# A change to a kernel

A Trainium2 kernel in raw Bass. Each change is traced through the code before it is run; then its result is given, and at the end why.

## The inputs

The reference program's inputs, by name, type and shape:

~~~text
x: float32 [16, 128, 128]
ctx_1024: float32 [16, 77, 128]
g_xattn: float32 [1]
g_ffn: float32 [1]
L0_xattn_Wq: float32 [128, 128]
L0_xattn_Wk: float32 [128, 128]
L0_xattn_Wv: float32 [128, 128]
L0_xattn_gru_wih: float32 [384, 128]
L0_xattn_gru_whh: float32 [384, 128]
L0_xattn_gru_bih: float32 [384]
L0_xattn_gru_bhh: float32 [384]
L0_xattn_slot_norm_w: float32 [128]
L0_xattn_input_norm_w: float32 [128]
L0_ffn_Wg: float32 [128, 8]
L0_ffn_W_in: float32 [8, 128, 512]
L0_ffn_W_out: float32 [8, 256, 128]
~~~

## The kernel

This version passes the check below. Parts that the changes do not touch are left out, as marked.

~~~python
from contextlib import ExitStack
import concourse.bass as bass
from concourse import mybir
F32 = mybir.dt.float32
BF16 = mybir.dt.bfloat16
I32 = mybir.dt.int32
ALU = mybir.AluOpType
ACT = mybir.ActivationFunctionType
AX = mybir.AxisListType
P = 128
D = 128
K = 128
NUM_ITERS = 3
LN_EPS = 1e-5
# ... lines 15 to 17 left out
GB = 4
GN = GB * K
TOPK = 2
def flamingo_block(nc, x, ctx_in, g_xattn, g_ffn, Wq, Wk, Wv, wih, whh, bih, bhh, slot_w, input_w, Wg, W_in, W_out,
                   out):
    B, _, _ = x.shape
    M = ctx_in.shape[1]
    E = Wg.shape[1]
    F = W_out.shape[1]
    G = B // GB
    NS = G * NUM_ITERS
    CAP = -(-TOPK * B * K * 5 // (4 * E))
    CH = CAP // P
    WIN = 2 * CAP
# ... lines 32 to 38 left out
    NCT = [6, 5, 5]
# ... lines 40 to 42 left out
    with ExitStack() as st:
        def sb(name, shape, dt=F32):
            return st.enter_context(nc.sbuf_tensor(name, shape, dt))
# ... lines 46 to 48 left out
        windows = nc.dram_tensor("windows", [E * WIN, ROW], F32, kind="Internal").ap()
        x_tok = sb("x_tok", [P, B, D])
        ctx_tok = sb("ctx_tok", [M, B, D])
        wq_sb = sb("wq_sb", [P, D])
        wk_sb = sb("wk_sb", [P, D])
        wv_sb = sb("wv_sb", [P, D])
        wih_sb = sb("wih_sb", [P, 3, D])
        whh_sb = sb("whh_sb", [P, 3, D])
        wg_sb = sb("wg_sb", [P, E])
        prow = sb("prow", [8, D])
        gts = sb("gts", [P, 2])
        tg = sb("tg", [P, 2])
        win_w = sb("win_w", [P, 2, 2 * F])
        wout_w = sb("wout_w", [P, 2, FC, D])
        ident = sb("ident", [P, P])
# ... lines 64 to 70 left out
        cols = sb("cols", [P, 8])
        hcols = sb("hcols", [P, 6])
        rzb = sb("rzb", [P, 2])
        wvT = sb("wvT", [P, D])
        mT = sb("mT", [P, D])
# ... lines 76 to 82 stand in the diff
        cms = sb("cms", [M, B])
        rstd_c = sb("rstd_c", [M, B])
        st6 = sb("st6", [P, B, 6])
        mv0 = sb("mv0", [P, B, 2])
        vi0 = sb("vi0", [P, B])
# ... lines 88 to 93 stand in the diff
        ssum = sb("ssum", [P, GB])
        sjunk = sb("sjunk", [P, GB, D])
        sms = sb("sms", [P, GB])
        scores = sb("scores", [P, GB, M])
# ... lines 98 to 111 left out
        cand = sb("cand", [P, GN])
        diff = sb("diff", [P, GN])
        gdiff = sb("gdiff", [P, GN])
# ... lines 115 to 123 stand in the diff
        osum = sb("osum", [P, TOPK * E])
        before = sb("before", [P, G + 1, TOPK * E], BF16)
        earg = sb("earg", [P, GB, E])
# ... lines 127 to 129 left out
        nw_i = sb("nw_i", [P, GB], I32)
        nw_y = sb("nw_y", [P, GB])
        nw_t = sb("nw_t", [P, GB])
        prod = sb("prod", [P, GB, TOPK, E])
# ... lines 134 to 156 left out
        bank = [st.enter_context(nc.psum_tensor(f"bank{i}", [P, 512], F32)) for i in range(8)]
        score_ps, turn_ps = bank[0], bank[1]
# ... lines 159 to 161 left out
        names = ("ld_rows ld_wqk ld_wv ld_whh ld_wih ld_wg ld_g consts ident_ok pre_mm pre_act pre_dve cols_ok "
                 "csq_ok csum_ok cms_ok rstdc_ok st0_ok mv0_ok ve0_ok rs0_ok sq0_ok sqe_ok rstd_ready slots0_ok "
                 "hcols_ok biases_ok tg_ok vones_ok "
# ... lines 165 to 171 stand in the diff
        S = {n: sem(n) for n in names}
        ld_share = [sem(f"ld_share{g}") for g in range(G)]
# ... lines 174 to 202 stand in the diff
            sp.wait_ge(S["consts"], 4)
            for e in range(E):
                dst = windows[e * WIN + CAP:(e + 1) * WIN, :].rearrange("(p c) r -> p (c r)", c=CH)
                sp.dma_start(dst, zeros[:]).then_inc(S["zeroed"], 16)
            for g in range(TOPK * G):
                sp.dma_start(shares[g * GN:(g + 1) * GN, :].rearrange("(p c) d -> p (c d)", c=GB),
                             zeros[:, 0:GN]).then_inc(S["prefilled"], 16)
            sp.wait_ge(S["start_ok"], 1)
            sp.wait_ge(S["scattered"], 16 * B * TOPK)
            for e in range(E):
                first = sp.value_load(start[0:1, e:e + 1], min_val=e * WIN, max_val=e * WIN + CAP)
                if e >= 2:
                    sp.wait_ge(S["winT_done"], e - 1)
                    sp.wait_ge(S["gate_ok"], e - 1)
# ... lines 217 to 219 left out
                if e >= 2:
                    sp.wait_ge(S["unit_done"], 2 * FC * (e - 1))
                    sp.dma_start(win_w[:, e % 2, :], W_in[e]).then_inc(S[f"ld_win{e % 2}"], 16)
                    sp.wait_ge(S["outB_done"], e - 1)
                    sp.dma_start(wout_w[:, e % 2], W_out[e].rearrange("(c p) h -> p c h", p=P))\
                        .then_inc(S[f"ld_wout{e % 2}"], 16)
            for k in range(2):
                sp.wait_ge(S[f"shared{k}"], 16 * CH * E // 2)
# ... lines 228 to 233 left out
            for g in range(G):
                sp.wait_ge(S["out_ready"], g + 1)
                sp.dma_start(out[g * GB:(g + 1) * GB].rearrange("b p d -> p b d"),
                             x1[:, g * GB:(g + 1) * GB, :]).then_inc(S["stored"], 16)
            sp.wait_ge(S["stored"], 16 * G)
        @block.gpsimd
        def _(pool):
            pool.memset(neg_half[:], -0.5).then_inc(S["consts"], 1)
            pool.memset(ident[:], 0.0).then_inc(S["ident_ok"], 1)
# ... lines 243 to 248 stand in the diff
                               pattern=[[1, P]], channel_multiplier=-1).then_inc(S["consts"], 1)
            pool.memset(zeros[:], 0.0).then_inc(S["consts"], 1)
# ... lines 251 to 255 left out
                      allow_small_or_imprecise_dtypes=True).then_inc(S["consts"], 1)
            pool.iota(rows_sb[:, :, TOK1], [[P, B]], base=1, channel_multiplier=1,
# ... lines 258 to 279 stand in the diff
                pool.wait_ge(S["rstd_ready"], G + s - 2)
                pool.tensor_scalar(sms[:], ssum[:], 1.0 / D, RMS_EPS, ALU.mult, ALU.add)\
                    .then_inc(S["sms_ready"], 1)
                pool.wait_ge(S["sms_ready"], s - 1)
                pool.wait_ge(S["scores_out"], s)
# ... lines 285 to 290 stand in the diff
                    pool.wait_ge(S["zeroed"], 16 * E)
                for b in range(g * GB, (g + 1) * GB):
                    for k in range(TOPK):
# ... lines 294 to 298 left out
            for e in range(E):
                pool.wait_ge(S["idx_ok"], e + 1)
                if e == 0:
                    pool.wait_ge(S["prefilled"], 16 * TOPK * G)
# ... lines 303 to 309 left out
        def _(act):
            def load_x(g):
                act.dma_start(x_tok[:, g * GB:(g + 1) * GB, :],
                              x[g * GB:(g + 1) * GB].rearrange("b p d -> p b d")).then_inc(ld_x[g], 16)
# ... lines 314 to 326 stand in the diff
                for b in range(g * GB, (g + 1) * GB):
                    act.wait_ge(ld_ctx[0 if b < CT0[1] else 1 if b < CT0[2] else 2], 16)
                    last = nc.scalar.activation(csq[:, b, :], ctx_tok[:, b, :], ACT.Square,
                                                accum_out=csum[:, b:b + 1])
                last.then_inc(S["csum_ok"], 1)
            def take(i):
                what, part, bk, who = jobs[i]
                act.wait_ge(S["pre_mm"], i + 1)
                if what == "ctxT":
                    b0, n = CT0[part], NCT[part]
                    src, dst = bank[bk][:, 0:n * M], ctxT[:, b0:b0 + n, :].rearrange("p b m -> p (b m)")
                elif what == "slots0T":
                    src = bank[bk][:]
                    dst = slotsT[:, part * GB:(part + 1) * GB, :].rearrange("p b k -> p (b k)")
                else:
                    src = bank[bk][:, 0:3 * D]
# ... lines 343 to 358 stand in the diff
                if not isinstance(s, int) or s >= 2:
                    act.wait_ge(S["upd_done"], s - 1)
# ... lines 361 to 374 left out
            def candidate(s):
                act.wait_ge(S["narg_ready"], s + 1)
                if not isinstance(s, int) or s >= 1:
                    act.wait_ge(S["state_ready"], s)
                nc.scalar.activation(cand[:], narg[:], ACT.Tanh, bias=cols[:, 2:3]).then_inc(S["cand_ready"], 1)
            def step(s, g, with_stats=True, with_next=True):
# ... lines 381 to 385 left out
                nc.scalar.activation(updT[:], bank[2][:], ACT.Copy).then_inc(S["updT_out"], 1)
# ... lines 387 to 389 left out
                if not isinstance(s, int) or s >= 1:
                    act.wait_ge(S["rhn_ok"], s)
                nc.scalar.activation(hnb[:], hn_ps[:], ACT.Identity, bias=hcols[:, 5:6], scale=0.5)\
# ... lines 393 to 413 stand in the diff
                last.then_inc(S["rows_ready"], 1)
            def route_exp(g):
# ... lines 416 to 423 stand in the diff
            nc.scalar.activation(tg[:], gts[:], ACT.Tanh).then_inc(S["tg_ok"], 1)
            for s in range(NS - 2):
                step(s, s % G, with_stats=s >= 2)
            step(NS - 2, 2, with_stats=False)
# ... lines 428 to 437 stand in the diff
                if e >= 2:
                    act.wait_ge(S["unit_done"], 2 * FC * (e - 1))
                nc.scalar.activation(winT[:, e % 2, 0:4 * P], bank[4][:], ACT.Copy)
# ... lines 441 to 457 left out
        def _(pe):
            def prepare(i):
                what, part, bk, who = jobs[i]
                for k in range(i):
                    if jobs[k][2] == bk:
                        pe.wait_ge(*taken(k))
                if what == "params":
                    pe.wait_ge(S["ld_rows"], 64)
                    nc.tensor.transpose(bank[bk][:, 0:8], prow[:], ident[0:8, 0:8])
                    pe.wait_ge(S["ld_wqk"], 32)
                    nc.tensor.matmul(bank[bk][:, 256:384], wk_sb[:], wq_sb[:], start=True, stop=True)
                    pe.wait_ge(S["ld_wv"], 16)
                    last = nc.tensor.transpose(bank[bk][:, 128:256], wv_sb[:], ident[:])
                elif what == "ctxT":
                    pe.wait_ge(S["ident_ok"], 2)
                    pe.wait_ge(ld_ctx[part], 16)
                    for n in range(NCT[part]):
                        last = nc.tensor.transpose(bank[bk][:, n * M:(n + 1) * M], ctx_tok[:, CT0[part] + n, :],
                                                   ident[0:M, 0:M])
                elif what == "slots0T":
                    pe.wait_ge(S["slots0_ok"], part + 1)
# ... lines 479 to 484 stand in the diff
                    b0, n = CT0[part], NCT[part]
                    last = nc.tensor.matmul(bank[bk][:, 0:n * M], mT[:],
                                            ctxT[:, b0:b0 + n, :].rearrange("p b m -> p (b m)"),
                                            start=True, stop=True)
                elif what == "v":
                    pe.wait_ge(*taken(job("params", 0)))
                    last_b = part * GB + GB - 1
                    pe.wait_ge(*taken(job("ctxT", 0 if last_b < CT0[1] else 1 if last_b < CT0[2] else 2)))
                    for j in range(GB):
                        last = nc.tensor.matmul(bank[bk][0:M, j * D:(j + 1) * D], ctxT[:, part * GB + j, :], wvT[:],
                                                start=True, stop=True)
                else:
                    pe.wait_ge(S["ld_" + what[:3]], 16)
                    w = {"whhT": whh_sb, "wihT": wih_sb}[what]
                    for c in range(3):
                        last = nc.tensor.transpose(bank[bk][:, c * D:(c + 1) * D], w[:, c, :], ident[:])
                last.then_inc(S["pre_mm"], 1)
            def score(s, g):
                if not isinstance(s, int) or s >= 1:
                    pe.wait_ge(S["scores_out"], s)
                if not isinstance(s, int) or s >= G:
# ... lines 506 to 512 stand in the diff
                pe.wait_ge(S["scores_out"], s + 1)
                if stats_before is not None:
# ... lines 515 to 518 left out
            def turn_state(s, g):
                pe.wait_ge(S["state_ready"], s + 1)
                for j in range(GB):
                    last = nc.tensor.transpose(turn_ps[:, j * D:(j + 1) * D], slotsT[:, g * GB + j, :], ident[:])
                last.then_inc(S["state_turned"], 1)
# ... lines 524 to 550 left out
            def gates_x(s):
                pe.wait_ge(S["updT_out"], s + 1)
                nc.tensor.matmul(hr_ps[:], wihT[:, 0, :], updT[:], start=False, stop=True).then_inc(S["r_gate"], 1)
                nc.tensor.matmul(hz_ps[:], wihT[:, 1, :], updT[:], start=False, stop=True).then_inc(S["z_gate"], 1)
# ... lines 555 to 580 stand in the diff
                for j in range(1, GB):
                    for k in range(j, GB):
                        nc.tensor.matmul(o[:, k * W:(k + 1) * W], ones_b[:], now[:, (j - 1) * W:j * W],
                                         start=False, stop=False, skip_group_check=True)
# ... lines 585 to 594 stand in the diff
            def step(s, g, stats_before):
                update(s, g)
                if not isinstance(s, int) or s >= 2:
# ... lines 598 to 604 left out
            for s in range(NS - 2):
# ... lines 606 to 628 stand in the diff
            def turn_window(e):
# ... lines 630 to 672 left out
        def _(dve):
            def bc(ap, n):
                return ap.unsqueeze(ap.ndim).to_broadcast(list(ap.shape) + [n])
            nc.vector.memset(before[:, 0, :], 0.0).then_inc(S["before_ok"], 1)
            nc.vector.memset(rows_sb[:, :, D + 1:ROW], 0.0).then_inc(S["vones_ok"], 1)
            nc.vector.memset(v_one[:, :, D:D + 1], 1.0).then_inc(S["vones_ok"], 1)
            def norm_x(g):
                dve.wait_ge(ld_x[g], 16)
                for b in range(g * GB, (g + 1) * GB):
                    last = nc.vector.bn_stats(st6[:, b, :], x_tok[:, b, :])
                last.then_inc(S["st0_ok"], 1)
                dve.wait_ge(S["st0_ok"], g + 1)
                for b in range(g * GB, (g + 1) * GB):
                    last = nc.vector.bn_aggr(mv0[:, b, :], st6[:, b, :])
                last.then_inc(S["mv0_ok"], 1)
                c = slice(g * GB, (g + 1) * GB)
                dve.wait_ge(S["mv0_ok"], g + 1)
                nc.vector.tensor_scalar(ve0[:, c], mv0[:, c, 1], LN_EPS, None, ALU.add).then_inc(S["ve0_ok"], 1)
                dve.wait_ge(S["ve0_ok"], g + 1)
                nc.vector.reciprocal(vi0[:, c], ve0[:, c]).then_inc(S["sq0_ok"], 1)
                dve.wait_ge(S["sq0_ok"], 2 * g + 1)
# ... lines 694 to 703 stand in the diff
                        .then_inc(S["cols_ok"], 1)
                    nc.vector.tensor_scalar(mT[:], bank[bk][:, 256:384], cols[:, 7:8], SCALE, ALU.mult, ALU.mult)\
# ... lines 706 to 735 stand in the diff
                nc.vector.tensor_reduce(nmax_raw[:], turn_ps[0:M, :].rearrange("p (b k) -> p b k", k=K), AX.X,
# ... lines 737 to 742 left out
            def norm_probs(s, g):
                dve.wait_ge(S["exp_done"], s + 1)
                nc.vector.reciprocal(zinv[:], zsum[:]).then_inc(S["zinv_ok"], 1)
                dve.wait_ge(S["zinv_ok"], s + 1)
                nc.vector.tensor_tensor(probs[:, g % 2], probs[:, g % 2], bc(zinv[:], K), ALU.mult)\
                    .then_inc(S["probs_ready"], 1)
            def norm_update(s):
                dve.wait_ge(S["upd_done"], s + 1)
                for h in range(2):
                    src = bank[2 + h][:].rearrange("p (b w) -> p b w", w=256)[:, :, D]
# ... lines 753 to 759 left out
                for h in range(2):
                    src = bank[2 + h][:].rearrange("p (b w) -> p b w", w=256)[:, :, 0:D]
# ... lines 762 to 769 left out
            def cand_arg(s):
# ... lines 771 to 774 left out
                nc.vector.tensor_tensor(narg[:], rhn[:], xn_ps[:], ALU.add).then_inc(S["narg_ready"], 1)
            def new_state(s, g):
                state = slotsT[:, g * GB:(g + 1) * GB, :].rearrange("p b k -> p (b k)")
                dve.wait_ge(S["cand_ready"], s + 1)
                nc.vector.tensor_tensor(diff[:], state, cand[:], ALU.subtract).then_inc(S["diff_ok"], 1)
# ... lines 780 to 784 left out
                nc.vector.scalar_tensor_tensor(state, gdiff[:], 0.5, cand[:], ALU.mult, ALU.add)\
                    .then_inc(S["state_ready"], 1)
# ... lines 787 to 800 left out
            def link(ins):
                n_ft[0] += 1
                ins.then_inc(S["ft"], 1)
                dve.wait_ge(S["ft"], n_ft[0])
            def residual(g):
                c = slice(g * GB, (g + 1) * GB)
                dve.wait_ge(S["state_turned"], NS - G + g + 1)
                dve.wait_ge(S["tg_ok"], 2)
# ... lines 809 to 814 stand in the diff
                link(last)
# ... lines 816 to 856 stand in the diff
                link(nc.vector.tensor_reduce(rk, prod[:], AX.X, ALU.add))
                nc.vector.tensor_scalar(far[:], rk, float(CAP), FAR, ALU.is_ge, ALU.mult)
                nc.vector.tensor_tensor(dest_f[:, :, 0], brow[:, :, 0], rk[:, :, 0], ALU.subtract)
                link(nc.vector.scalar_tensor_tensor(dest_f[:, :, 1], rk[:, :, 1], 1.0, brow[:, :, 1], ALU.add,
                                                    ALU.add))
                nc.vector.tensor_tensor(dest[:, c, :], dest_f[:], far[:], ALU.add)
                dve.wait_ge(S["ex_ok"], g + 1)
                link(nc.vector.tensor_reduce(pz[:], ex[:], AX.X, ALU.add))
# ... lines 865 to 879 stand in the diff
            cand_arg(s - 1)
            norm_update(s)
            scale_scores(s + 1, 3)
            residual(0)
# ... lines 884 to 905 stand in the diff
            nc.vector.tensor_tensor(start[:], first_row[:], start_f[:], ALU.subtract)\
                .then_inc(S["start_ok"], 1)
            def expert_rows(e):
# ... lines 909 to 931 left out
                nc.vector.tensor_tensor(idx[:, e % 2, :], m_t[:], m_z[:], ALU.add).then_inc(S["idx_ok"], 1)
                nc.vector.scalar_tensor_tensor(m_g[:, e % 2, :], m_d[:], tg[:, 1:2], m_i[:], ALU.mult, ALU.mult)\
                    .then_inc(S["gate_ok"], 1)
            def take_out(e, h):
# ... lines 936 to 938 left out
                nc.vector.tensor_tensor(y[:, e % 2, c0:c1, :],
                                        bank[6 + h][:, 0:(c1 - c0) * D].rearrange("p (c d) -> p c d", d=D),
                                        bc(m_g[:, e % 2, c0:c1], D), ALU.mult).then_inc(S["y_ready"], 1)
            for e in range(E):
                expert_rows(e)
                for u in range(2 * FC):
# ... lines 945 to 950 left out
                    nc.vector.tensor_tensor(hid[:, e % 2, f, c0:c1], act_a[:, q % 2, 0:c1 - c0],
                                            bank[2 * (q % 2) + 1][:, 0:c1 - c0], ALU.mult).then_inc(S["hid_done"], 1)
# ... lines 953 to 981 left out
~~~

## The check

Each version is built for the chip and then run in the instruction-level simulator with its race detector on. The run must end, and the outputs must be finite and agree with the reference within bounds. A version can fail by a data race, a semaphore race, a deadlock, NaN or inf, wrong values, a read of memory that it has not written, or a refusal by the build. The simulator fills memory that was never written with NaN and refuses most reads of bytes that still belong to an earlier tile. The race detector takes semaphore waits and drains, with what follows from them, as order. Queue order serves between TensorE's matmuls and transposes, except in the row-tile case below; on another engine it does not order a compute instruction's write after an earlier compute instruction's read, whatever the distance. It also counts as data races, when nothing orders them, two engines on one PSUM bank and 32-partition quadrant, reads included; two matmuls from different row tiles of one tiling mode into one bank and quadrant; and two Pool instructions in which different Q7 cores both read or both write the same 16 partitions, the cores being counted from each operand's start partition. A wait on an engine's compute instruction covers its earlier compute instructions. Most reads of SBUF or PSUM bytes last written under another tensor's name are refused, padding included.

## Change 1, to the kernel above

~~~diff
--- before.py
+++ after.py
@@ -76,7 +76,7 @@
         wihT = sb("wihT", [P, 3, D])
         whhT = sb("whhT", [P, 3, D])
         ctxT = sb("ctxT", [P, B, M])
-        score_w = sb("score_w", [P, B, M])
+        score_w = sb("score_w", [P, B, M + E])
         v_one = sb("v_one", [M, B, D + 1])
         csq = sb("csq", [M, B, D])
         csum = sb("csum", [M, B])
@@ -88,6 +88,7 @@
         ve0 = sb("ve0", [P, B])
         rs0 = sb("rs0", [P, B])
         sq0 = sb("sq0", [P, B])
+        std0 = sb("std0", [P, B])
         slots0 = sb("slots0", [P, B, D])
         slotsT = sb("slotsT", [P, B, K])
         rstd = sb("rstd", [P, B])
@@ -115,9 +116,11 @@
         x1 = sb("x1", [P, B, D])
         rows_sb = sb("rows_sb", [P, B, ROW])
         mv1 = sb("mv1", [P, B, 2])
-        ve1 = sb("ve1", [P, GB])
+        ve1 = sb("ve1", [P, G, GB])
         rs1 = sb("rs1", [P, B])
-        rowsT = sb("rowsT", [P, GN])
+        centre = sb("centre", [P, P])
+        xw = sb("xw", [P, B, E])
+        logit = sb("logit", [P, GB, E])
         srt = sb("srt", [P, GB, E])
         who = sb("who", [P, GB, E], mybir.dt.uint32)
         oh = sb("oh", [P, 2, GB, TOPK, E], BF16)
@@ -165,7 +168,7 @@
                  "upd_done upd_out updT_done updT_out state_turned stats_sum sms_ready scores_done scores_out "
                  "scoresT_done nmaxraw_ok nmax_ready exp_done zinv_ok probs_ready asum_ok ainv_ok hn_done hn_out "
                  "r_gate z_gate n_gate r_done z_done rhn_ok narg_ready cand_ready diff_ok gdiff_ok state_ready "
-                 "x1_ready st1_ok mv1_ok ve1_ok rs1_ok rows_ready rowsT_done rowsT_out lg_done ft earg_ok ex_ok "
+                 "x1_ready st1_ok mv1_ok ve1_ok rs1_ok rows_ready lg_done logit_ok centre_ok wgc_ok std0_ok xw_ok nmr_ok ft earg_ok ex_ok "
                  "oh_ok before_ok rank_out rank_done dest_ok cnt_done start_ok zeroed prefilled scattered "
                  "win_read0 win_read1 winT_done winT_out unit_done gelu_done hid_done outA_done outB_done "
                  "moe idx_ok gate_ok y_ready shared0 shared1 sum_ok out_ready stored ld_win0 ld_win1 ld_wout0 ld_wout1 tf").split()
@@ -174,29 +177,36 @@
         ld_ctx = [sem(f"ld_ctx{c}") for c in range(3)]
         ld_x = [sem(f"ld_x{g}") for g in range(G)]
         block = st.enter_context(nc.Block())
-        jobs = [("ctxT", 0, 1, "act"), ("slots0T", 0, 4, "act"), ("params", 0, 0, "dve"), ("score_w", 0, 5, "dve"),
-                ("ctxT", 1, 2, "act"), ("ctxT", 2, 3, "act"), ("v", 0, 6, "dve"), ("slots0T", 1, 7, "act"),
-                ("whhT", 0, 4, "act"), ("wihT", 0, 5, "act"), ("v", 1, 6, "dve"), ("score_w", 1, 2, "dve"),
-                ("slots0T", 2, 3, "act"), ("v", 2, 7, "dve"), ("score_w", 2, 4, "dve"), ("v", 3, 5, "dve"),
-                ("slots0T", 3, 6, "act")]
-        FIRST = 9
+        jobs = [("ctxT", 0, 1, "act"), ("params", 0, 0, "dve"), ("slots0T", 0, 4, "act"), ("score_w", 0, 5, "dve"),
+                ("ctxT", 1, 2, "act"), ("ctxT", 2, 3, "act"), ("router", 0, 6, "dve"), ("v", 0, 7, "dve"),
+                ("slots0T", 1, 4, "act"), ("whhT", 0, 5, "act"), ("wihT", 0, 6, "act"), ("v", 1, 2, "dve"),
+                ("score_w", 1, 3, "dve"), ("slots0T", 2, 4, "act"), ("v", 2, 7, "dve"), ("score_w", 2, 5, "dve"),
+                ("v", 3, 6, "dve"), ("slots0T", 3, 4, "act")]
+        FIRST = 7
         def taken(i):
             return S["pre_" + jobs[i][3]], sum(j[3] == jobs[i][3] for j in jobs[:i + 1])
         def job(what, part):
             return [j[:2] for j in jobs].index((what, part))
         @block.sync
         def _(sp):
-            for c in range(3):
+            def load_ctx(c):
                 c0, n = CT0[c], NCT[c]
                 sp.dma_start(ctx_tok[:, c0:c0 + n, :], ctx_in[c0:c0 + n].rearrange("b m d -> m b d"))\
                     .then_inc(ld_ctx[c], 16)
-                if c == 0:
-                    sp.dma_start(wk_sb[:], Wk).then_inc(S["ld_wqk"], 16)
-                    sp.dma_start(wq_sb[:], Wq).then_inc(S["ld_wqk"], 16)
-                    sp.dma_start(wv_sb[:], Wv).then_inc(S["ld_wv"], 16)
+            load_ctx(0)
+            sp.dma_start(wk_sb[:], Wk).then_inc(S["ld_wqk"], 16)
+            sp.dma_start(wq_sb[:], Wq).then_inc(S["ld_wqk"], 16)
+            for i, v in enumerate((slot_w, input_w)):
+                sp.dma_start(prow[6 + i:7 + i, :], v.rearrange("(a p) -> a p", a=1)).then_inc(S["ld_rows"], 16)
+            sp.dma_start(wv_sb[:], Wv).then_inc(S["ld_wv"], 16)
+            sp.dma_start(wg_sb[:], Wg).then_inc(S["ld_wg"], 16)
+            load_ctx(1)
+            load_ctx(2)
             sp.dma_start(whh_sb[:], whh.rearrange("(c p) d -> p c d", p=P)).then_inc(S["ld_whh"], 16)
             sp.dma_start(wih_sb[:], wih.rearrange("(c p) d -> p c d", p=P)).then_inc(S["ld_wih"], 16)
-            sp.dma_start(wg_sb[:], Wg).then_inc(S["ld_wg"], 16)
+            for i, v in enumerate((g_xattn, g_ffn)):
+                sp.dma_start(gts[:, i:i + 1], v.rearrange("(a b) -> a b", a=1).to_broadcast([P, 1]))\
+                    .then_inc(S["ld_g"], 16)
             for e in range(2):
                 sp.dma_start(win_w[:, e, :], W_in[e]).then_inc(S[f"ld_win{e}"], 16)
                 sp.dma_start(wout_w[:, e], W_out[e].rearrange("(c p) h -> p c h", p=P)).then_inc(S[f"ld_wout{e}"], 16)
@@ -243,6 +253,8 @@
             pool.wait_ge(S["ident_ok"], 1)
             pool.affine_select(out=ident[:], in_=ident[:], compare_op=ALU.not_equal, fill=1.0, base=0,
                                pattern=[[-1, P]], channel_multiplier=1).then_inc(S["ident_ok"], 1)
+            pool.wait_ge(S["ident_ok"], 2)
+            pool.tensor_scalar(centre[:], ident[:], -1.0 / D, None, ALU.add).then_inc(S["centre_ok"], 1)
             pool.memset(ones_b[:], 1.0).then_inc(S["consts"], 1)
             pool.wait_ge(S["consts"], 2)
             pool.affine_select(out=tri[:], in_=ones_b[:], compare_op=ALU.is_gt, fill=0.0, base=0,
@@ -258,22 +270,31 @@
                       allow_small_or_imprecise_dtypes=True).then_inc(S["consts"], 1)
             def power(dst, src, n, done):
                 pool.tensor_tensor(dst, src, neg_half[0:dst.shape[0], 0:n], ALU.pow).then_inc(done, 1)
-            for g in range(G):
+            def rstd_x(g):
+                pool.wait_ge(S["ve0_ok"], g + 1)
+                power(rs0[:, g * GB:(g + 1) * GB], ve0[:, g * GB:(g + 1) * GB], GB, S["rs0_ok"])
+            def rstd_slots(g):
+                pool.wait_ge(S["sqe_ok"], g + 1)
+                power(rstd[:, g * GB:(g + 1) * GB], sq0[:, g * GB:(g + 1) * GB], GB, S["rstd_ready"])
+            def rstd_ctx(g):
                 c = slice(g * GB, (g + 1) * GB)
-                pool.wait_ge(S["ve0_ok"], g + 1)
-                power(rs0[:, c], ve0[:, c], GB, S["rs0_ok"])
-                pool.wait_ge(S["rs0_ok"], g + 1)
-                for b in range(g * GB, (g + 1) * GB):
-                    last = pool.tensor_scalar(slots0[:, b, :], x_tok[:, b, :], mv0[:, b, 0:1], rs0[:, b:b + 1],
-                                              ALU.subtract, ALU.mult)
-                last.then_inc(S["slots0_ok"], 1)
                 pool.wait_ge(S["csum_ok"], g + 1)
                 pool.tensor_scalar(cms[:, c], csum[:, c], 1.0 / D, RMS_EPS, ALU.mult, ALU.add)\
                     .then_inc(S["cms_ok"], 1)
                 pool.wait_ge(S["cms_ok"], g + 1)
                 power(rstd_c[:, c], cms[:, c], GB, S["rstdc_ok"])
-                pool.wait_ge(S["sqe_ok"], g + 1)
-                power(rstd[:, c], sq0[:, c], GB, S["rstd_ready"])
+            rstd_x(0)
+            rstd_slots(0)
+            rstd_x(1)
+            rstd_ctx(0)
+            rstd_slots(1)
+            rstd_x(2)
+            rstd_ctx(1)
+            rstd_x(3)
+            rstd_slots(2)
+            rstd_ctx(2)
+            rstd_slots(3)
+            rstd_ctx(3)
             def step(s, g):
                 c = slice((g - 2) % G * GB, (g - 2) % G * GB + GB)
                 pool.wait_ge(S["stats_sum"], s - 1)
@@ -285,6 +306,9 @@
                 power(rstd[:, c], sms[:], GB, S["rstd_ready"])
             for s in range(2, NS - 2):
                 step(s, s % G)
+            for g in range(2):
+                pool.wait_ge(S["ve1_ok"], g + 1)
+                power(rs1[:, g * GB:(g + 1) * GB], ve1[:, g, :], GB, S["rs1_ok"])
             def place(g):
                 pool.wait_ge(S["dest_ok"], g + 1)
                 if g == 0:
@@ -314,13 +338,8 @@
             load_x(0)
             for i, v in enumerate((bih, bhh)):
                 act.dma_start(prow[3 * i:3 * i + 3, :], v.rearrange("(c p) -> c p", p=D)).then_inc(S["ld_rows"], 16)
-            for i, v in enumerate((slot_w, input_w)):
-                act.dma_start(prow[6 + i:7 + i, :], v.rearrange("(a p) -> a p", a=1)).then_inc(S["ld_rows"], 16)
             for g in range(1, G):
                 load_x(g)
-            for i, v in enumerate((g_xattn, g_ffn)):
-                act.dma_start(gts[:, i:i + 1], v.rearrange("(a b) -> a b", a=1).to_broadcast([P, 1]))\
-                    .then_inc(S["ld_g"], 16)
             act.wait_ge(S["consts"], 1)
             nc.scalar.activation(tg[:, 0:1], neg_half[:, 0:1], ACT.Exp).then_inc(S["tg_ok"], 1)
             def context_squares(g):
@@ -343,16 +362,11 @@
                     dst = {"whhT": whhT, "wihT": wihT}[what][:].rearrange("p c d -> p (c d)")
                 nc.scalar.activation(dst, src, ACT.Copy).then_inc(S["pre_act"], 1)
             context_squares(0)
-            take(0)
-            take(1)
+            for i in (0, 2, 4, 5):
+                take(i)
             context_squares(1)
-            take(4)
-            take(5)
-            take(7)
-            take(8)
-            take(9)
-            context_squares(2)
-            context_squares(3)
+            for i in (8, 9):
+                take(i)
             def exps(s, g):
                 par = g % 2
                 act.wait_ge(S["nmax_ready"], s + 1)
@@ -393,21 +407,14 @@
                     .then_inc(S["hn_out"], 1)
                 if with_next:
                     exps(s + 1, (g + 1) % G)
-                else:
-                    rows_out(0)
                 act.wait_ge(S["r_gate"], s + 1)
                 nc.scalar.activation(tr[:], hr_ps[:], ACT.Tanh, bias=rzb[:, 0:1], scale=0.5).then_inc(S["r_done"], 1)
                 act.wait_ge(S["z_gate"], s + 1)
                 if not isinstance(s, int) or s >= 1:
                     act.wait_ge(S["gdiff_ok"], s)
                 nc.scalar.activation(tz[:], hz_ps[:], ACT.Tanh, bias=rzb[:, 1:2], scale=0.5).then_inc(S["z_done"], 1)
-            def rows_out(g):
-                act.wait_ge(S["rowsT_done"], g + 1)
-                if g:
-                    act.wait_ge(S["lg_done"], g)
-                nc.scalar.activation(rowsT[:], bank[0][:], ACT.Copy).then_inc(S["rowsT_out"], 1)
             def rows(g):
-                act.wait_ge(S["rs1_ok"], g + 1)
+                act.wait_ge(S["nmr_ok"], g + 1)
                 for b in range(g * GB, (g + 1) * GB):
                     last = nc.scalar.activation(rows_sb[:, b, 0:D], x1[:, b, :], ACT.Identity,
                                                 bias=nmr[:, b:b + 1], scale=rs1[:, b:b + 1])
@@ -416,8 +423,11 @@
                 act.wait_ge(S["earg_ok"], g + 1)
                 nc.scalar.activation(ex[:], earg[:], ACT.Exp).then_inc(S["ex_ok"], 1)
             exps(0, 0)
-            take(12)
-            take(16)
+            take(10)
+            context_squares(2)
+            context_squares(3)
+            take(13)
+            take(17)
             act.wait_ge(S["biases_ok"], 1)
             act.wait_ge(S["ld_g"], 32)
             act.wait_ge(S["tg_ok"], 1)
@@ -428,10 +438,11 @@
             rows(0)
             step(NS - 1, 3, with_stats=False, with_next=False)
             route_exp(0)
+            rows(1)
             candidate(NS - 1)
-            for g in range(1, G):
+            route_exp(1)
+            for g in range(2, G):
                 rows(g)
-                rows_out(g)
                 route_exp(g)
             def turn_out(e):
                 act.wait_ge(S["winT_done"], e + 1)
@@ -479,6 +490,10 @@
                     for j in range(GB):
                         last = nc.tensor.transpose(bank[bk][:, j * K:(j + 1) * K], slots0[:, part * GB + j, :],
                                                    ident[:])
+                elif what == "router":
+                    pe.wait_ge(S["ld_wg"], 16)
+                    pe.wait_ge(S["centre_ok"], 1)
+                    last = nc.tensor.matmul(bank[bk][:, 0:E], centre[:], wg_sb[:], start=True, stop=True)
                 elif what == "score_w":
                     pe.wait_ge(*taken(job("params", 0)))
                     pe.wait_ge(*taken(job("ctxT", part)))
@@ -506,7 +521,7 @@
                     pe.wait_ge(S["state_ready"], s - G + 1)
                 for j in range(GB):
                     b = g * GB + j
-                    last = nc.tensor.matmul(score_ps[:, j * M:(j + 1) * M], slotsT[:, b, :], score_w[:, b, :],
+                    last = nc.tensor.matmul(score_ps[:, j * (M + E):(j + 1) * (M + E)], slotsT[:, b, :], score_w[:, b, :],
                                             start=True, stop=True)
                 last.then_inc(S["scores_done"], 1)
             def turn_scores(s, stats_before):
@@ -555,26 +570,22 @@
                 if not isinstance(s, int) or s >= 1:
                     pe.wait_ge(S["narg_ready"], s)
                 nc.tensor.matmul(xn_ps[:], wihT[:, 2, :], updT[:], start=True, stop=True).then_inc(S["n_gate"], 1)
-            def turn_rows(g):
-                pe.wait_ge(S["rows_ready"], g + 1)
+            def logits(g):
+                pe.wait_ge(S["state_ready"], NS - G + g + 1)
+                pe.wait_ge(S["scores_out"], NS)
                 if g:
-                    pe.wait_ge(S["rowsT_out"], g)
+                    pe.wait_ge(S["logit_ok"], g)
                 for j in range(GB):
-                    last = nc.tensor.transpose(bank[0][:, j * P:(j + 1) * P], rows_sb[:, g * GB + j, 0:D], ident[:])
-                last.then_inc(S["rowsT_done"], 1)
-            def logits(g):
-                pe.wait_ge(S["rowsT_out"], g + 1)
-                if g:
-                    pe.wait_ge(S["rank_out"], g)
-                for j in range(GB):
-                    last = nc.tensor.matmul(bank[3][:, j * E:(j + 1) * E], rowsT[:, j * P:(j + 1) * P], wg_sb[:],
-                                            start=True, stop=True)
+                    last = nc.tensor.matmul(bank[0][:, 384 + j * E:384 + (j + 1) * E], slotsT[:, g * GB + j, :],
+                                            score_w[:, 0, M:M + E], start=True, stop=True)
                 last.then_inc(S["lg_done"], 1)
             def ranks(g):
                 W = TOPK * E
-                o = bank[3][:, 256:256 + GB * W]
+                o = bank[3][:, 0:GB * W]
                 now = oh[:, g % 2].rearrange("p t k e -> p (t k e)")
                 pe.wait_ge(S["before_ok"], g + 1)
+                if g:
+                    pe.wait_ge(S["rank_out"], g)
                 pe.wait_ge(S["oh_ok"], g + 1)
                 nc.tensor.matmul(o, ones_b[:], before[:, g, :].unsqueeze(1).to_broadcast([P, GB, W]),
                                  start=True, stop=False)
@@ -585,10 +596,13 @@
                 nc.tensor.matmul(o, tri[:], now, start=False, stop=True).then_inc(S["rank_done"], 1)
             for i in range(FIRST):
                 prepare(i)
+            pe.wait_ge(*taken(job("slots0T", 0)))
+            pe.wait_ge(*taken(job("router", 0)))
             score(0, 0)
-            prepare(FIRST)
+            for i in range(FIRST, FIRST + 3):
+                prepare(i)
             turn_scores(0, None)
-            for i in range(FIRST + 1, len(jobs)):
+            for i in range(FIRST + 3, len(jobs)):
                 prepare(i)
             pe.wait_ge(*taken(len(jobs) - 1))
             pe.wait_ge(*taken(job("v", 3)))
@@ -606,23 +620,24 @@
                 step(s, s % G, (S["stats_sum"], s - 1) if s >= 2 else None)
             step(NS - 2, 2, (S["x1_ready"], 1))
             s, g = NS - 1, 3
+            logits(0)
             update(s, g)
             turn_state(s - 2, 1)
             turn_update(s)
             gate_hn(s, g)
-            pe.wait_ge(S["ld_wg"], 16)
-            turn_rows(0)
             gates_h(s, g)
-            logits(0)
             gates_x(s)
             ranks(0)
-            for g in range(1, G):
-                if g + 1 < G:
-                    pe.wait_ge(S["x1_ready"], g + 1)
-                    turn_state(NS - G + g + 1, g + 1)
-                turn_rows(g)
-                logits(g)
-                ranks(g)
+            logits(1)
+            pe.wait_ge(S["x1_ready"], 2)
+            turn_state(NS - 2, 2)
+            logits(2)
+            ranks(1)
+            logits(3)
+            pe.wait_ge(S["x1_ready"], 3)
+            turn_state(NS - 1, 3)
+            ranks(2)
+            ranks(3)
             pe.wait_ge(S["before_ok"], G + 1)
             nc.tensor.matmul(bank[7][:, 0:E], ones_b[:], before[:, G, 0:E], start=True, stop=True)\
                 .then_inc(S["cnt_done"], 1)
@@ -694,10 +709,21 @@
                 nc.vector.tensor_tensor(vi0[:, c], vi0[:, c], mv0[:, c, 1], ALU.mult).then_inc(S["sq0_ok"], 1)
                 dve.wait_ge(S["sq0_ok"], 2 * g + 2)
                 nc.vector.tensor_scalar(sq0[:, c], vi0[:, c], RMS_EPS, None, ALU.add).then_inc(S["sqe_ok"], 1)
+            def apply_x(g):
+                dve.wait_ge(S["rs0_ok"], g + 1)
+                for b in range(g * GB, (g + 1) * GB):
+                    last = nc.vector.tensor_scalar(slots0[:, b, :], x_tok[:, b, :], mv0[:, b, 0:1], rs0[:, b:b + 1],
+                                                   ALU.subtract, ALU.mult)
+                last.then_inc(S["slots0_ok"], 1)
+                c = slice(g * GB, (g + 1) * GB)
+                nc.vector.tensor_tensor(std0[:, c], ve0[:, c], rs0[:, c], ALU.mult).then_inc(S["std0_ok"], 1)
             def take(i):
                 what, part, bk, who = jobs[i]
                 dve.wait_ge(S["pre_mm"], i + 1)
-                if what == "params":
+                if what == "router":
+                    nc.vector.tensor_copy(score_w[:, :, M:M + E], bank[bk][:, 0:E].unsqueeze(1)
+                                          .to_broadcast([P, B, E])).then_inc(S["pre_dve"], 1)
+                elif what == "params":
                     nc.vector.tensor_copy(cols[:], bank[bk][:, 0:8]).then_inc(S["cols_ok"], 1)
                     dve.wait_ge(S["cols_ok"], 1)
                     nc.vector.tensor_scalar(wvT[:], bank[bk][:, 128:256], cols[:, 7:8], None, ALU.mult)\
@@ -706,30 +732,25 @@
                         .then_inc(S["pre_dve"], 1)
                 elif what == "score_w":
                     b0, n = CT0[part], NCT[part]
-                    nc.vector.tensor_scalar(score_w[:, b0:b0 + n, :].rearrange("p b m -> p (b m)"),
-                                            bank[bk][:, 0:n * M], cols[:, 6:7], None, ALU.mult)\
-                        .then_inc(S["pre_dve"], 1)
+                    nc.vector.tensor_scalar(score_w[:, b0:b0 + n, 0:M],
+                                            bank[bk][:, 0:n * M].rearrange("p (b m) -> p b m", m=M), cols[:, 6:7],
+                                            None, ALU.mult).then_inc(S["pre_dve"], 1)
                 else:
                     c = slice(part * GB, (part + 1) * GB)
                     dve.wait_ge(S["rstdc_ok"], part + 1)
                     nc.vector.tensor_tensor(v_one[:, c, 0:D], bank[bk][0:M, :].rearrange("p (b d) -> p b d", d=D),
                                             bc(rstd_c[:, c], D), ALU.mult).then_inc(S["pre_dve"], 1)
-            norm_x(0)
-            take(2)
-            take(3)
-            nc.vector.tensor_scalar(hcols[:], cols[:, 0:6], 0.5, None, ALU.mult).then_inc(S["hcols_ok"], 1)
-            norm_x(1)
-            dve.wait_ge(S["hcols_ok"], 1)
-            nc.vector.tensor_tensor(rzb[:], hcols[:, 0:2], hcols[:, 3:5], ALU.add).then_inc(S["biases_ok"], 1)
-            dve.wait_ge(S["rstdc_ok"], 1)
-            take(6)
-            dve.wait_ge(S["vones_ok"], 2)
             def scale_scores(s, g):
                 dve.wait_ge(S["scores_done"], s + 1)
                 dve.wait_ge(S["rstd_ready"], s + 1)
                 if not isinstance(s, int) or s >= 1:
                     dve.wait_ge(S["scoresT_done"], s)
-                nc.vector.tensor_tensor(scores[:], score_ps[:, 0:GB * M].rearrange("p (b m) -> p b m", m=M),
+                src = score_ps[:, 0:GB * (M + E)].rearrange("p (b m) -> p b m", m=M + E)
+                if isinstance(s, int) and s < G:
+                    dve.wait_ge(S["std0_ok"], s + 1)
+                    nc.vector.tensor_tensor(xw[:, g * GB:(g + 1) * GB, :], src[:, :, M:M + E],
+                                            bc(std0[:, g * GB:(g + 1) * GB], E), ALU.mult).then_inc(S["xw_ok"], 1)
+                nc.vector.tensor_tensor(scores[:], src[:, :, 0:M],
                                         bc(rstd[:, g * GB:(g + 1) * GB], M), ALU.mult).then_inc(S["scores_out"], 1)
             def neg_max(s, g):
                 dve.wait_ge(S["scoresT_done"], s + 1)
@@ -809,6 +830,8 @@
                 nc.vector.scalar_tensor_tensor(x1[:, c, :].rearrange("p b d -> p (b d)"), turn_ps[:], tg[:, 0:1],
                                                x_tok[:, c, :].rearrange("p b d -> p (b d)"), ALU.mult, ALU.add)\
                     .then_inc(S["x1_ready"], 1)
+            def moments(g):
+                c = slice(g * GB, (g + 1) * GB)
                 dve.wait_ge(S["x1_ready"], g + 1)
                 for b in range(g * GB, (g + 1) * GB):
                     last = nc.vector.bn_stats(st6[:, b, :], x1[:, b, :])
@@ -816,41 +839,61 @@
                 for b in range(g * GB, (g + 1) * GB):
                     last = nc.vector.bn_aggr(mv1[:, b, :], st6[:, b, :])
                 link(last)
-                link(nc.vector.tensor_scalar(ve1[:], mv1[:, c, 1], LN_EPS, None, ALU.add))
-                link(nc.vector.tensor_scalar(nw_i[:], ve1[:].bitcast(I32), 1, None, ALU.logical_shift_right))
+                nc.vector.tensor_scalar(ve1[:, g, :], mv1[:, c, 1], LN_EPS, None, ALU.add).then_inc(S["ve1_ok"], 1)
+            def rstd_newton(g):
+                dve.wait_ge(S["ve1_ok"], g + 1)
+                v = ve1[:, g, :]
+                link(nc.vector.tensor_scalar(nw_i[:], v.bitcast(I32), 1, None, ALU.logical_shift_right))
                 link(nc.vector.tensor_scalar(nw_y[:].bitcast(I32), nw_i[:], -1.0, float(0x5F3759DF), ALU.mult, ALU.add))
                 for i in range(3):
                     link(nc.vector.tensor_tensor(nw_t[:], nw_y[:], nw_y[:], ALU.mult))
-                    link(nc.vector.scalar_tensor_tensor(nw_t[:], nw_t[:], -0.5, ve1[:], ALU.mult, ALU.mult))
-                    dst = rs1[:, c] if i == 2 else nw_y[:]
-                    link(nc.vector.scalar_tensor_tensor(dst, nw_t[:], 1.5, nw_y[:], ALU.add, ALU.mult))
+                    link(nc.vector.scalar_tensor_tensor(nw_t[:], nw_t[:], -0.5, v, ALU.mult, ALU.mult))
+                    dst = rs1[:, g * GB:(g + 1) * GB] if i == 2 else nw_y[:]
+                    last = nc.vector.scalar_tensor_tensor(dst, nw_t[:], 1.5, nw_y[:], ALU.add, ALU.mult)
+                    if i < 2:
+                        link(last)
+                last.then_inc(S["rs1_ok"], 1)
+            def shift(g):
+                c = slice(g * GB, (g + 1) * GB)
+                dve.wait_ge(S["rs1_ok"], g + 1)
                 nc.vector.scalar_tensor_tensor(nmr[:, c], mv1[:, c, 0], -1.0, rs1[:, c], ALU.mult, ALU.mult)\
-                    .then_inc(S["rs1_ok"], 1)
+                    .then_inc(S["nmr_ok"], 1)
             def choose(g):
                 q = g % 2
                 dve.wait_ge(S["lg_done"], g + 1)
                 dve.wait_ge(S["consts"], 8)
+                dve.wait_ge(S["xw_ok"], g + 1)
+                nc.vector.scalar_tensor_tensor(logit[:], bank[0][:, 384:384 + GB * E]
+                                               .rearrange("p (t e) -> p t e", e=E), tg[:, 0:1],
+                                               xw[:, g * GB:(g + 1) * GB, :], ALU.mult, ALU.add)\
+                    .then_inc(S["logit_ok"], 1)
+                dve.wait_ge(S["logit_ok"], g + 1)
                 for j in range(GB):
-                    last = nc.vector.max(srt[:, j, :], bank[3][:, j * E:(j + 1) * E])
+                    last = nc.vector.max(srt[:, j, :], logit[:, j, :])
                 link(last)
                 for j in range(GB):
-                    last = nc.vector.max_index(who[:, j, :], srt[:, j, :], bank[3][:, j * E:(j + 1) * E])
+                    last = nc.vector.max_index(who[:, j, :], srt[:, j, :], logit[:, j, :])
                 link(last)
                 nc.vector.tensor_tensor(oh[:, q], eid[:].unsqueeze(1).unsqueeze(1).to_broadcast([P, GB, TOPK, E]),
                                         bc(who[:, :, 0:TOPK], E), ALU.is_equal).then_inc(S["oh_ok"], 1)
-                nc.vector.tensor_tensor(earg[:], srt[:], srt[:, :, 0:1].to_broadcast([P, GB, E]), ALU.subtract)\
-                    .then_inc(S["earg_ok"], 1)
+                nc.vector.tensor_tensor(earg[:], srt[:], srt[:, :, 0:1].to_broadcast([P, GB, E]), ALU.subtract)
                 nc.vector.tensor_scalar(brow[:], who[:, :, 0:TOPK], float(WIN), CAP - 1.0, ALU.mult, ALU.add)
                 dve.wait_ge(S["oh_ok"], g + 1)
                 link(nc.vector.tensor_reduce(osum[:], oh[:, q].rearrange("p t k e -> p (k e) t"), AX.X, ALU.add))
                 nc.vector.tensor_tensor(before[:, g + 1, :], before[:, g, :], osum[:], ALU.add)\
                     .then_inc(S["before_ok"], 1)
                 nc.vector.tensor_copy(rows_sb[:, g * GB:(g + 1) * GB, EX1], who[:, :, 1])
+            def scale_logits(g):
+                dve.wait_ge(S["oh_ok"], g + 1)
+                dve.wait_ge(S["rs1_ok"], g + 1)
+                dve.wait_ge(S["before_ok"], g + 2)
+                nc.vector.tensor_tensor(earg[:], earg[:], bc(rs1[:, g * GB:(g + 1) * GB], E), ALU.mult)\
+                    .then_inc(S["earg_ok"], 1)
             def route(g):
                 c = slice(g * GB, (g + 1) * GB)
                 rk = rows_sb[:, c, RK:RK + TOPK]
                 dve.wait_ge(S["rank_done"], g + 1)
-                nc.vector.tensor_tensor(prod[:], oh[:, g % 2], bank[3][:, 256:256 + GB * TOPK * E]
+                nc.vector.tensor_tensor(prod[:], oh[:, g % 2], bank[3][:, 0:GB * TOPK * E]
                                         .rearrange("p (t k e) -> p t k e", k=TOPK, e=E), ALU.mult)\
                     .then_inc(S["rank_out"], 1)
                 dve.wait_ge(S["rank_out"], g + 1)
@@ -865,15 +908,30 @@
                 link(nc.vector.reciprocal(pz[:], pz[:]))
                 nc.vector.tensor_tensor(rows_sb[:, c, PR:PR + TOPK], ex[:, :, 0:TOPK], bc(pz[:], TOPK), ALU.mult)\
                     .then_inc(S["dest_ok"], 1)
+            norm_x(0)
+            norm_x(1)
+            apply_x(0)
+            take(1)
+            take(3)
+            take(6)
+            apply_x(1)
             scale_scores(0, 0)
             norm_x(2)
+            dve.wait_ge(S["rstdc_ok"], 1)
             neg_max(0, 0)
+            dve.wait_ge(S["vones_ok"], 2)
+            take(7)
             norm_x(3)
-            take(10)
+            apply_x(2)
+            norm_probs(0, 0)
             take(11)
-            norm_probs(0, 0)
-            for i in (13, 14, 15):
+            take(12)
+            nc.vector.tensor_scalar(hcols[:], cols[:, 0:6], 0.5, None, ALU.mult).then_inc(S["hcols_ok"], 1)
+            apply_x(3)
+            for i in (14, 15, 16):
                 take(i)
+            dve.wait_ge(S["hcols_ok"], 1)
+            nc.vector.tensor_tensor(rzb[:], hcols[:, 0:2], hcols[:, 3:5], ALU.add).then_inc(S["biases_ok"], 1)
             for s in range(NS - 2):
                 step(s, s % G)
             s, g = NS - 2, 2
@@ -884,22 +942,39 @@
             neg_max(s + 1, 3)
             new_state(s - 1, 1)
             norm_probs(s + 1, 3)
+            moments(0)
             reset_gate(s)
             s, g = NS - 1, 3
             cand_arg(s - 1)
+            choose(0)
             norm_update(s)
+            residual(1)
+            shift(0)
+            scale_logits(0)
             new_state(s - 1, 2)
-            residual(1)
-            choose(0)
+            moments(1)
             reset_gate(s)
             cand_arg(s)
             route(0)
             new_state(s, 3)
-            for g in range(1, G):
-                choose(g)
-                route(g)
-                if g + 1 < G:
-                    residual(g + 1)
+            shift(1)
+            choose(1)
+            scale_logits(1)
+            residual(2)
+            route(1)
+            moments(2)
+            rstd_newton(2)
+            shift(2)
+            choose(2)
+            scale_logits(2)
+            residual(3)
+            route(2)
+            moments(3)
+            rstd_newton(3)
+            shift(3)
+            choose(3)
+            scale_logits(3)
+            route(3)
             dve.wait_ge(S["cnt_done"], 1)
             link(nc.vector.tensor_copy(cnt[:], bank[7][:, 0:E]))
             link(nc.vector.tensor_scalar(start_f[:], cnt[:], float(CAP), None, ALU.min))
~~~

### Trace

1. The diff, in order.
 - Buffers: `score_w` widens to M+E columns. `std0`, `centre`, `xw` and `logit` are new, `rowsT` goes, and `ve1` becomes [P, G, GB].
 - Semaphores: `rowsT_done/out` leave; `logit_ok centre_ok wgc_ok std0_ok xw_ok nmr_ok` enter.
 - `jobs` is reordered with a router job in bank 6, and FIRST is 7.
 - Loads move between the sync and ACT queues.
 - Pool builds `centre`, splits the rstd work, gives `slots0` to DVE, and computes `rs1` for groups 0 and 1.
 - ACT: takes are renumbered, `rows_out` is removed, `rows` waits on `nmr_ok`, and `rows(1)` is put before `candidate(NS - 1)`.
 - PE: router matmul, wider scores, `logits` from `slotsT` into bank 0 columns 384 on, ranks at bank 3 column 0.
 - DVE: `apply_x`, `moments`, `rstd_newton`, `shift`, `scale_logits`, and a new tail order.

2. Sizes. NCT sums to 16 batches, so B=16, G=4, NS=12. Six context blocks must fit a 512-column bank, so M is at most 85. `max` writes E values per row into `srt`, which points to E=8. Scores then need 4(M+8), at most 372 columns, below 384; logits end at 384+32=416. Bank 0 holds both.

3. Does the job table reuse a bank too early? `prepare` waits for `taken(k)` on every earlier job of the same bank. ACT takes 0,2,4,5,8,9,10,13,17 and DVE takes 1,3,6,7,11,12,14,15,16, each matching its jobs in table order, so the counts agree. `score(0, 0)` overwrites bank 0 after `taken(job("router", 0))`, which is `pre_dve` 3; that covers params (1) and score_w (2). Closed.

4. Does the preamble hang? DVE runs `norm_x(0)`, `norm_x(1)`, `apply_x(0)`; Pool's `rstd_x(0)` gives `rs0_ok` 1. `take(6)` needs the router matmul, hence `ld_wg` and `centre_ok`, both issued ahead. `scale_scores(0, 0)` wants `rstd_ready` 1 from `rstd_slots(0)`. `neg_max(0, 0)` wants `scoresT_done` 1, behind jobs 7, 8 and 9; job 8 wants `slots0_ok` 2 from `apply_x(1)`, earlier on DVE. Job 14 wants `rstdc_ok` 3, hence `csum_ok` 3 from `context_squares(2)`, which ACT runs after `exps(0, 0)` and `take(10)`. `apply_x(3)` wants `rs0_ok` 4, and Pool reaches `rstd_x(3)` after `csum_ok` 2. No cycle here.

5. Who writes the new columns and buffers? The router take fills `score_w[:, :, M:M + E]` for all 16 batches before the first score. `xw` is written in `scale_scores` for s=0..3, guarded by `std0_ok` s+1. `scores_out` sits on the later DVE instruction, so the check's rule that a wait covers earlier instructions of that engine covers the `xw` read before bank 0 is rewritten. `centre` is read from `ident` after `ident_ok` 2.

6. Is the algebra right? `std0 = ve0 * rs0` is the root of variance plus eps, so normalised x dotted with centred Wg, times `std0`, is centred x dotted with Wg. `tg` times the slot product is added, and `rs1` scales the sorted differences. A positive scale leaves the order of experts unchanged. This matches the LN logits.

7. Bank 0 in the tail: `logits(0)` waits `state_ready` 9 and `scores_out` 12. Later groups wait `logit_ok` g, raised after DVE read the last logits. A PSUM bank collision, which the Trainium skill's PSUM page says is raised for accesses by two engines in one bank and quadrant, is excluded by these waits. `ranks` waits `rank_out` g before rewriting bank 3.

8. Tail of DVE for s=11, first part: `cand_arg(10)`, `choose(0)`, `norm_update(11)`, `residual(1)`, `shift(0)`. Does ACT's `rows(0)`, which waits `nmr_ok` 1 before `step(11)`, block this? `choose(0)` needs `lg_done` 1, which PE issues before `update(11)`. `norm_update(11)` needs `upd_done` 12 and `probs_ready` 12 precedes it. `shift(0)` needs `rs1_ok` 1 from Pool after `ve1_ok` 1 in `moments(0)`. None of the printed waits needs ACT's step 11. `nmr_ok` reaches 1 and ACT goes on.

9. The next stretch. DVE:
 `scale_logits(0)`, `new_state(10, 2)`, `moments(1)`, `reset_gate(11)`, `cand_arg(11)`, `route(0)`, `new_state(s, 3)`, then `shift(1)`.
 ACT: `step(NS - 1, 3, ...)`, `route_exp(0)`, `rows(1)`, `candidate(NS - 1)`.
 `route(0)` gets `ex_ok` 1 from `route_exp(0)`, since `earg_ok` 1 came from `scale_logits(0)`. It passes.

10. Can `new_state(11, 3)` start? It holds `dve.wait_ge(S["cand_ready"], s + 1)`, so value 12. `candidate` increments `cand_ready` once per call, after `narg_ready` s+1. DVE forms `narg` for s-1 within section s, so the `step` calls, in the loop and the two after it, account for candidates 0..10; the line that calls it is left out, but the explicit `candidate(NS - 1)` is the one for s=11 and the twelfth. `narg_ready` 12 comes from `cand_arg(11)`, after which DVE has gone on to `route(0)` and `new_state(11)`.

11. What stands before `candidate(NS - 1)` on ACT? `rows(1)`, whose first line is `act.wait_ge(S["nmr_ok"], g + 1)`, value 2. The only increment of `nmr_ok` is at the end of `shift`, once per group. `shift(0)` supplied 1; `shift(1)` supplies 2 and stands after `new_state(s, 3)` on DVE. Could Pool supply it? Pool raises only `rs1_ok`, which reaches 2 through `moments(1)` but does not raise `nmr_ok`.

12. So ACT stays at `nmr_ok` >= 2 with the value 1, and DVE stays at `cand_ready` >= 12 with the value 11. Each waits on an instruction behind the other's wait. Could the ACT wait be passed out of order? The Trainium skill's TensorE page calls ScalarE and VectorE queues strict FIFO, so `candidate(NS - 1)` cannot overtake `rows(1)`, nor `shift(1)` overtake `new_state`. PE also stops: `logits(1)` and `turn_state(NS - 2, 2)` can pass, but `logits(2)` waits `logit_ok` 2 from `choose(1)`, behind the same DVE wait.

13. Remaining places, briefly. `earg` is rewritten in `choose(1)` after `route(0)` waited `ex_ok` 1, so ACT's read is done. `rstd_newton` is used only for groups 2 and 3, so Pool and DVE increments of `rs1_ok` do not mix in time: group 2 follows `shift(1)`, which waits `rs1_ok` 2. Step 2's space growth is small.

14. Weighing: steps 3 to 8 and 13 found no earlier fault. The cycle of steps 10 to 12 depends on no timing and arises on every schedule, before any output is stored. The forecast is that the run stops with ACT at `rows(1)` and DVE at `new_state(11, 3)`.

Verdict before the run: it deadlocks (chance of passing: 3 in 100).

### Result

The version deadlocked.

~~~text
DeadlockException: Deadlock detected!
simulate(): machine quiescent with 26 timeline(s) still parked — deadlock:
  Core 0: DVE waits for ACT, ACT waits for DVE.
  Core 0: DVE is stuck at I-2661 (TensorTensor, kernel.py:800): cand_ready (Sem155) is 11 and must be >= 12. ACT I-959 (Activation, kernel.py:393) would add 1, but comes 5 instructions after I-953, where ACT is stuck.
  Core 0: ACT is stuck at I-953 (Ac
~~~

## Trying a fix

Steps 10 to 12 found this fault: the message's DVE wait, `cand_ready` 11 against 12, is in `new_state(11, 3)`, and ACT I-953, whose line is cut, fits `rows(1)` wanting `nmr_ok` 2. Putting `shift(1)` before `new_state(s, 3)` keeps the change's ACT order.

~~~diff
--- before.py
+++ after.py
@@ -957,6 +957,6 @@
             cand_arg(s)
             route(0)
+            shift(1)
             new_state(s, 3)
-            shift(1)
             choose(1)
             scale_logits(1)
~~~

`shift(1)` needs only `rs1_ok` 2, which Pool raises after `ve1_ok` 2 from the earlier `moments(1)`. `nmr_ok` 2 then frees `rows(1)`, and `candidate(NS - 1)` supplies `cand_ready` 12. No count or size changes. For groups 2 and 3 each `shift` precedes its `rows` with no candidate between them. The risk is a race or wrong value in the tail that the deadlock hid; the printed waits there close. Chance of passing: 88 in 100.

The patched version passed the check.

The pass confirms that the patch cures the deadlock and that nothing checked stood hidden behind it; the patched version was not run on a chip. It adds no semaphore and keeps `rows(1)` ahead of `candidate(NS - 1)`. It adds one order: `new_state(s, 3)` now also stands behind the `rs1_ok` wait of `shift(1)`, and so behind Pool's `power` for group 1.

## Why change 1 failed

Two in-order queues must not each hold, behind the wait at which it stands, the increment that the other awaits. Before the change, `candidate(NS - 1)` stood ahead of the loop over `rows(g)`, and the `rs1_ok` 2 that `rows(1)` awaited came from `residual(1)`, ahead of `new_state(s, 3)`; either prevented the cycle. A chip would hang too (not run): the Trainium skill's page on hangs lists unsatisfiable semaphore waits as a cause.

The trace in hindsight. The forecast was right, and by the real cause. Steps 10 to 12 decided it, and they hold.

Step 10 inferred eleven earlier candidates from a left-out call; the message's value of 11 settles that. Step 2 took M at most 85 and E as 8 from indirect signs. The pass of the patched version supports steps 3 to 9 and 13 in the simulator, since it differs from the failing version only in the place of `shift(1)`.

To carry over. When calls on an in-order engine are reordered, check for each wait whose place changed whether the increment it needs stands, on another engine, behind a wait that only a later call of this engine can meet, directly or through further engines.
